# A change to a kernel

A Trainium2 kernel in raw Bass. Each change is traced through the code before it is run; then its result is given, and at the end why.

## The inputs

The reference program's inputs, by name, type and shape:

~~~text
x: float32 [8, 256, 1024]
ctx_4096: float32 [8, 256, 1024]
mask_1x1xSxS2_bk0: bool [1, 1, 256, 256]
g_xattn: float32 [1]
g_ffn: float32 [1]
L0_xattn_Wq: float32 [1024, 4096]
L0_xattn_Wk: float32 [1024, 1024]
L0_xattn_Wv: float32 [1024, 1024]
L0_xattn_Wo: float32 [4096, 1024]
L0_ffn_W_base: float32 [1024, 1024]
L0_ffn_b_base: float32 [1024]
L0_ffn_W_gate: float32 [8, 1024]
L0_ffn_W_thr: float32 [1, 1024]
L0_ffn_b_thr: float32 [1]
L0_ffn_A: float32 [8, 16, 1024]
L0_ffn_B: float32 [8, 1024, 16]
~~~

## The kernel

This version passes the check below. Parts that the changes do not touch are left out, as marked.

~~~python
import concourse.bass as bass
from concourse import mybir
from contextlib import ExitStack
F32 = mybir.dt.float32
F32R = mybir.dt.float32r
F16 = mybir.dt.float16
U8 = mybir.dt.uint8
ALU = mybir.AluOpType
ACT = mybir.ActivationFunctionType
AX = mybir.AxisListType.X
P = 128
NB, S, D = 8, 256, 1024
HQ, HK, DH = 32, 8, 128
GQ = HQ // HK
ROWS = NB * S
PAIR = 2 * S
NP = ROWS // PAIR
TP = PAIR // P
DC = D // P
# ... lines 20 to 31 left out
HS = 16.0
BS = 8.0
PAIRS_PER_HALF = 2
# ... lines 35 to 40 stand in the diff
        return
    eng.wait_ge(sem, value)
def build(nc, x, ctx, mask, g_xattn, g_ffn, wq, wk, wv, wo, w_base, b_base, w_gate, w_thr, b_thr, a_dn, b_up,
          tables, out):
    x_rows = x.rearrange("b s d -> (b s) d")
    ctx_rows = ctx.rearrange("b s d -> (b s) d")
# ... lines 47 to 49 left out
    v_scr = nc.dram_tensor("v_scr", (HK, NP, P, TP * 2 * DH), F16, kind="Internal").ap()
    xn_scr = nc.dram_tensor("xn_scr", (NP, P, 2 * DC * PAIR), F16, kind="Internal").ap()
    x1_scr = nc.dram_tensor("x1_scr", (ROWS, D), F32, kind="Internal").ap()
    with ExitStack() as whole:
        def sem(name):
            return whole.enter_context(nc.semaphore(name))
        def sb(stack, name, shape, dt):
            return stack.enter_context(nc.sbuf_tensor(name, shape, dt))
        bank = [whole.enter_context(nc.psum_tensor(f"bank{i}", [P, 512], F32)) for i in range(8)]
        tab = sb(whole, "tab", [P, 2 * S + P], F32)
        cos_k, sin_k, ident = tab[:, 0:S], tab[:, S:2 * S], tab[:, 2 * S:2 * S + P]
        cos_q = sb(whole, "cos_q", [P, S], F32)
        sin_q = sb(whole, "sin_q", [P, S], F32)
# ... lines 63 to 68 left out
        ph1 = ExitStack()
        wk_hi = sb(ph1, "wk_hi", [P, DC, D], F16)
        wk_lo = sb(ph1, "wk_lo", [P, DC, D], F16)
        ctx_raw = sb(ph1, "ctx_raw", [P, TP, D], F32)
        x_raw = sb(ph1, "x_raw", [P, TP, D], F32)
        wv_hi = sb(ph1, "wv_hi", [P, DC, D], F16)
        wv_lo = sb(ph1, "wv_lo", [P, DC, D], F16)
        ct_hi = sb(ph1, "ct_hi", [P, DC, PAIR], F16)
        ct_lo = sb(ph1, "ct_lo", [P, DC, PAIR], F16)
        xst = sb(ph1, "xst", [P, 2, DC, PAIR], F16)
        NST1 = 3
# ... lines 80 to 86 stand in the diff
        mask_u8 = sb(ph1, "mask_u8", [P, 2, S], U8)
        mask_f = sb(ph1, "mask_f", [P, 2, S], F32)
        row_any = sb(ph1, "row_any", [P, 2, 2], F32)
        row_wide = sb(ph1, "row_wide", [P, 2, P], F32)
        ones_w = sb(ph1, "ones_w", [P, P], F32)
        ph1.close()
        ph2 = ExitStack()
        xn = sb(ph2, "xn", [P, PAIRS_PER_HALF, 2, DC, PAIR], F16)
# ... lines 95 to 97 left out
        q_s = sb(ph2, "q_s", [P, 2, PAIR], F16)
        qa = sb(ph2, "qa", [P, PAIR], F32)
        qb = sb(ph2, "qb", [P, PAIR], F32)
# ... lines 101 to 111 left out
        wq_s, wo_s = (wq_even, wq_odd), (wo_even, wo_odd)
# ... lines 113 to 121 left out
        stats3 = sb(ph3, "stats3", [P, 2, 12], F32)
        mv3 = sb(ph3, "mv3", [P, 2, 16], F32)
        thr_bias = sb(ph3, "thr_bias", [P, 8], F32)
        sb(ph3, "gap_small", [P, 1600], F32)
        NX = 4
        x1t = sb(ph3, "x1t", [P, NX, D], F32)
# ... lines 128 to 135 left out
        xn2 = sb(ph3, "xn2", [P, 2, D], F32)
# ... lines 137 to 149 left out
        ctx_in = [sem(f"ctx_in{t}") for t in range(TP)]
        x_in = [sem(f"x_in{t}") for t in range(TP)]
        wst1_in = [sem(f"wst1_in{t}") for t in range(NST1)]
        wk_hi_set = sem("wk_hi_set")
        wk_lo_set = sem("wk_lo_set")
        wv_hi_set = sem("wv_hi_set")
        wv_scaled = sem("wv_scaled")
        wv_lo_set = sem("wv_lo_set")
        tr_done = sem("tr_done")
# ... lines 159 to 162 left out
        kr_a = sem("kr_a")
        kr_read = sem("kr_read")
        k_roped = sem("k_roped")
        k_hi = sem("k_hi")
        k_lo = sem("k_lo")
        v_hi = sem("v_hi")
        v_lo = sem("v_lo")
        ln1_stat = sem("ln1_stat")
        ln1_rstd = sem("ln1_rstd")
        ln1 = sem("ln1")
        mhalf_set = sem("mhalf_set")
        k_out = [sem("k_out0"), sem("k_out1")]
        v_out = sem("v_out")
        xn_out = sem("xn_out")
        wst2_in = [sem("wst2_in0"), sem("wst2_in1")]
        w_hi = sem("w_hi")
        w_lo = sem("w_lo")
        kv_in = [sem("kv_in0"), sem("kv_in1")]
        xn_in = [sem("xn_in0"), sem("xn_in1")]
        y_in = [sem("y_in0"), sem("y_in1")]
        y_out = [sem("y_out0"), sem("y_out1")]
        q_done = sem("q_done")
        q_a = sem("q_a")
        q_read = sem("q_read")
        q_roped = sem("q_roped")
        q_hi = sem("q_hi")
        q_lo = sem("q_lo")
        logits_done = sem("logits_done")
# ... lines 191 to 217 left out
        ln3_stat = sem("ln3_stat")
        ln3_rstd = sem("ln3_rstd")
        ln3 = sem("ln3")
# ... lines 221 to 233 left out
        NTR1 = 2 * DC * NP
        def transposes(more):
            order = []
# ... lines 237 to 246 stand in the diff
        def weight_banks():
            n = 0
            for f in range(2):
# ... lines 250 to 264 left out
        def _(sp):
            sp.dma_start(tab[:, :], tables).then_inc(tab_in, 16)
            for t in range(TP):
                sp.dma_start(ctx_raw[:, t, :], ctx_rows[t * P:(t + 1) * P, :]).then_inc(ctx_in[t], 16)
# ... lines 269 to 293 stand in the diff
                sp.dma_start(k_scr[g, q, :, :], kst[:, g % 2, :, :].rearrange("p a t -> p (a t)")
                             ).then_inc(k_out[g % 2], 16)
            def store_xn(q, more):
                sp.wait_ge(tr_lo, after_bank(q, more, "x", 7))
                sp.dma_start(xn_scr[q, :, :], xst[:, :, :, :].rearrange("p a c t -> p (a c t)")).then_inc(xn_out, 16)
            def store_v(q):
# ... lines 300 to 310 stand in the diff
                            sp.wait_ge(tr_done, after_bank(q, True, "x", 7))
                            sp.dma_start(x_raw[:, r, :], x_rows[bass.ds(q * PAIR + PAIR + r * P, P), :]
                                         ).then_inc(x_in[r], 16)
                    if more_ctx:
                        sp.wait_ge(tr_done, after_bank(q, True, "ctx", 2 * t + 1))
                        sp.dma_start(ctx_raw[:, t, :], ctx_rows[bass.ds(q * PAIR + 2 * PAIR + t * P, P), :]
                                     ).then_inc(ctx_in[t], 16)
                store_xn(q, True)
                store_v(q)
            pair_io(0, True)
            with sp.Fori(1, NP - 2) as q:
                pair_io(q, True)
# ... lines 323 to 328 stand in the diff
                if j < 4:
                    src = wq[2 * j * P:(2 * j + 2) * P, bass.ds(g * GQ * DH, GQ * DH)].rearrange(
                        "(c p) n -> p c n", p=P)
                    dst = wst2[:, j % 2, :].rearrange("p (c n) -> p c n", c=2)
                else:
                    src = wo[bass.ds(g * GQ * DH + (j - 4) * DH, P), :]
                    dst = wst2[:, j % 2, :]
                sp.dma_start(dst, src).then_inc(wst2_in[j % 2], 16)
# ... lines 337 to 341 left out
            def load_xn(b, half):
                sp.dma_start(xn[:, b, :, :, :].rearrange("p a c t -> p (a c t)"),
                             xn_scr[half * PAIRS_PER_HALF + b, :, :]).then_inc(xn_in[b], 16)
# ... lines 345 to 347 left out
            def load_y(b, half):
                sp.dma_start(y[:, b, :, :], y_rows(x_rows, b, half)).then_inc(y_in[b], 16)
            def store_y(b, half):
                sp.dma_start(y_rows(x1_scr, b, half), y[:, b, :, :]).then_inc(y_out[b], 16)
            sp.wait_ge(k_done, HK * NP)
# ... lines 353 to 383 stand in the diff
                    if turn and u == 5:
                        sp.wait_ge(q_done, 8 * it + 4)
                        load_xn(0, 1)
                    if isinstance(it, int) and it == HK:
                        if u == 1:
                            sp.wait_ge(q_done, 8 * it)
                            load_xn(1, 1)
                            for k in range(2):
                                sp.wait_ge(y_added[k], 8 * it - LAG)
# ... lines 393 to 396 left out
                        if u == 5:
                            for k in range(2):
                                sp.wait_ge(y_added[k], 8 * it)
# ... lines 400 to 414 left out
            def load_x1(i, slot):
                sp.dma_start(x1t[:, slot, :], x1_scr[bass.ds(i * P, P), :]).then_inc(x1_in[slot], 16)
            sp.wait_ge(w_lo, 8 * NIT)
            sp.wait_ge(q_done, NSTEP - GQ)
# ... lines 419 to 422 left out
            sp.wait_ge(q_done, NSTEP)
# ... lines 424 to 454 left out
        def _(pool):
            nc.gpsimd.memset(mhalf[:, :], -0.5).then_inc(mhalf_set, 1)
            pool.wait_ge(mhalf_set, 1)
# ... lines 458 to 477 stand in the diff
                    pool.wait_ge(exp_done, 2 * s + b + 1)
                    e_b = e_t[:, b, :, :].rearrange("p k t -> p (k t)")
                    nc.gpsimd.tensor_tensor(e_b, e_b, mask_t[:, :], ALU.mult).then_inc(masked, 1)
                    pool.wait_ge(masked, 2 * s + b + 1)
                    at_least(pool, esum_lo, s)
# ... lines 483 to 495 left out
            def biased(i, u):
                pool.wait_ge(ln3, i + 1)
                nc.gpsimd.tensor_tensor(x1t[:, u, :], x1t[:, u, :], bias_row[:, :], ALU.add).then_inc(x1_biased, 1)
# ... lines 499 to 507 left out
        def _(act):
            act.wait_ge(g_in, 32)
            nc.scalar.activation(gates[:, 2:4], gates[:, 0:2], ACT.Tanh).then_inc(tanh_g, 1)
            def bank_hi(n, par, dst):
                act.wait_ge(tr_done, n + 1)
                src = bank[par][:, :]
                if len(dst.shape) == 3:
                    src = src.rearrange("p (a b) -> p a b", a=dst.shape[1])
                nc.scalar.activation(dst, src, ACT.Copy).then_inc(tr_hi, 1)
# ... lines 517 to 530 stand in the diff
                    at_least(act, q_done, 8 * it if not isinstance(it, int) or it > 0 else 0)
                    dst = wq_s[par][:, 0, 2 * j:2 * j + 2, :].rearrange("p c n -> p (c n)")
                else:
# ... lines 534 to 547 stand in the diff
                        t, f = divmod(m, 2)
                        if kind == "ctx":
                            act.wait_ge(v_done, 2 * TP * q + 2 * (t + 1))
                            bank_hi(DC + 16 * q + k, k % 2, ct_hi[:, 4 * f:4 * f + 4, t * P:(t + 1) * P])
                        else:
                            at_least(act, xn_out, 16 * q)
                            bank_hi(DC + 16 * q + k, k % 2, xst[:, 0, m, :])
                    if v == 2 * TP:
                        continue
                    if not more:
                        split_piece(v, v, 0, 0)
                    t, f = divmod(v, 2)
                    act.wait_ge(v_done, 2 * TP * q + v + 1)
                    at_least(act, v_out, 16 * q)
                    nc.scalar.activation(vst[:, 4 * f:4 * f + 4, t, 0, :],
                                         bank[4 + v % 2][:, :].rearrange("p (g d) -> p g d", g=4),
                                         ACT.Copy, scale=VS / WS).then_inc(v_hi, 1)
            pair(0, True)
# ... lines 566 to 581 stand in the diff
            def steps(it, par, first=False, last=False):
                for u in range(SPI):
                    s = SPI * it + u
                    for b in range(2):
                        act.wait_ge(logits_done, 2 * s + b + 1)
# ... lines 587 to 593 left out
                        nc.scalar.activation(e_b, e_b, ACT.Exp, scale=MAX_ATTN).then_inc(exp_done, 1)
                    if first and u == GQ:
                        act.wait_ge(xn_out, 16 * NP)
# ... lines 597 to 603 stand in the diff
                    at_least(act, den_done, s)
                    nc.scalar.activation(esum_r[:, 0, :], esum[:, :], ACT.Copy).then_inc(esum_hi, 1)
                    if not (last and u == SPI - 1):
                        q_high(s + 1)
                    for b in range(2):
                        act.wait_ge(weighted, 2 * s + b + 1)
                        at_least(act, av_done, s)
                        nc.scalar.activation(w_s[:, 0, b, :, :], e_t[:, b, :, :], ACT.Copy).then_inc(p_hi, 1)
# ... lines 612 to 617 left out
            def bank3_hi(n, dst, src, scale=1.0):
                act.wait_ge(tr3_done, n + 1)
                nc.scalar.activation(dst, src, ACT.Copy, scale=scale).then_inc(tr3_hi, 1)
            act.wait_ge(q_done, NSTEP)
# ... lines 622 to 630 left out
            def tile(i, par, more):
# ... lines 632 to 640 left out
                nc.scalar.activation(hwt[:, 0, :], bank[7][:, 0:P], ACT.Copy).then_inc(hwt_hi, 1)
# ... lines 642 to 649 left out
        def _(dve):
# ... lines 651 to 657 left out
            def bank_lo(n, par, dst, hi):
                dve.wait_ge(tr_hi, n + 1)
                src = bank[par][:, :]
                if len(dst.shape) == 3:
                    src = src.rearrange("p (a b) -> p a b", a=dst.shape[1])
                nc.vector.tensor_tensor(dst, src, hi, ALU.subtract).then_inc(tr_lo, 1)
            for m in range(DC):
# ... lines 665 to 676 stand in the diff
                    hi, lo = (wq_s[par][:, k, 2 * j:2 * j + 2, :].rearrange("p c n -> p (c n)") for k in range(2))
                else:
                    hi, lo = (wo_s[par][:, k, j - 4, :] for k in range(2))
                nc.vector.scalar_tensor_tensor(lo, wst2[:, j % 2, :], WS, hi, ALU.mult, ALU.subtract
                                               ).then_inc(w_lo, 1)
# ... lines 682 to 688 left out
            def masks_and_gates():
# ... lines 690 to 692 left out
                link(nc.vector.tensor_tensor(cos_q[:, :], bank[7][:, 0:S], cos_k, ALU.mult))
                link(nc.vector.tensor_tensor(sin_q[:, :], bank[7][:, 0:S], sin_k, ALU.mult))
                dve.wait_ge(tanh_g, 1)
# ... lines 696 to 702 stand in the diff
                groups = st.rearrange("p (g k) -> p g k", k=3)
                dve.wait_ge(stat, 8 * n + 1)
                nc.vector.tensor_reduce(m[:, 1:2], groups[:, :, 1], AX, ALU.add).then_inc(stat, 1)
                dve.wait_ge(stat, 8 * n + 2)
                nc.vector.tensor_scalar(m[:, 0:1], m[:, 1:2], 0.25, None, ALU.mult).then_inc(stat, 1)
                dve.wait_ge(stat, 8 * n + 3)
                nc.vector.tensor_scalar(m[:, 4:8], groups[:, :, 1], m[:, 0:1], None, ALU.subtract).then_inc(stat, 1)
                dve.wait_ge(stat, 8 * n + 4)
                nc.vector.scalar_tensor_tensor(m[:, 8:12], m[:, 4:8], D / 4.0, m[:, 4:8], ALU.mult, ALU.mult
                                               ).then_inc(stat, 1)
                dve.wait_ge(stat, 8 * n + 5)
                nc.vector.tensor_tensor(m[:, 12:16], m[:, 8:12], groups[:, :, 2], ALU.add).then_inc(stat, 1)
                dve.wait_ge(stat, 8 * n + 6)
# ... lines 716 to 726 stand in the diff
                half = [P // 2, 2, S]
                lo, hi = slice(0, P // 2), slice(P // 2, P)
                nc.vector.tensor_tensor(ra[:, :].rearrange(two, b=2), src[:, :].rearrange(two, b=2),
                                        cos.unsqueeze(1).broadcast_to(wide), ALU.mult).then_inc(a_set, 1)
                nc.vector.tensor_tensor(rb[lo, :].rearrange(two, b=2), src[hi, :].rearrange(two, b=2),
                                        sin[hi, :].unsqueeze(1).broadcast_to(half), ALU.mult)
                nc.vector.tensor_tensor(rb[hi, :].rearrange(two, b=2), src[lo, :].rearrange(two, b=2),
                                        sin[lo, :].unsqueeze(1).broadcast_to(half), ALU.mult).then_inc(b_set, 1)
# ... lines 735 to 753 stand in the diff
                        t, f = divmod(m, 2)
                        cols = (slice(None), slice(4 * f, 4 * f + 4), slice(t * P, (t + 1) * P))
                        if kind == "ctx":
                            bank_lo(DC + 16 * q + k, k % 2, ct_lo[cols], ct_hi[cols])
                        else:
                            bank_lo(DC + 16 * q + k, k % 2, xst[:, 1, m, :], xst[:, 0, m, :])
                    if v == 2 * TP:
                        continue
                    if not more:
                        split_piece(v, v, 0)
                    t, f = divmod(v, 2)
                    dve.wait_ge(v_hi, 2 * TP * q + v + 1)
                    nc.vector.scalar_tensor_tensor(
                        vst[:, 4 * f:4 * f + 4, t, 1, :], bank[4 + v % 2][:, :].rearrange("p (g d) -> p g d", g=4),
                        VS / WS, vst[:, 4 * f:4 * f + 4, t, 0, :], ALU.mult, ALU.subtract).then_inc(v_lo, 1)
            pair(0, True)
            masks_and_gates()
# ... lines 771 to 783 stand in the diff
                                               o_s[:, pb, ph, 0, :], ALU.mult, ALU.subtract).then_inc(o_lo, 1)
            def add_y(s, yb, t, k, half):
                dve.wait_ge(y_done[k], s - LAG + 1)
                dve.wait_ge(y_in[yb], 16 * (1 + half))
# ... lines 788 to 795 stand in the diff
                    b_now, h = divmod(u, GQ)
                    lagged = not (first and u < GQ)
                    half = it // HK if b_now == 1 else ((it - 1) // HK if lagged else 0)
                    if not last:
                        split_piece(8 * it + 8 + u, u, 1 - par)
# ... lines 801 to 824 left out
                    for b in range(2):
                        dve.wait_ge(p_hi, 2 * s + b + 1)
                        nc.vector.tensor_tensor(w_s[:, 1, b, :, :], e_t[:, b, :, :], w_s[:, 0, b, :, :],
                                                ALU.subtract).then_inc(p_lo, 1)
# ... lines 829 to 834 left out
            steps(NIT - 1, 1, last=True)
            o_low(NSTEP - 1, PAIRS_PER_HALF - 1, GQ - 1)
# ... lines 837 to 843 stand in the diff
            banks = list(weight_banks())
            def banks_beside(k):
                for i in beside(k):
                    n, hi, lo, src, scale = banks[i]
                    bank3_lo(n, lo, hi, src, scale)
# ... lines 849 to 864 left out
            def output(i, slot, par):
# ... lines 866 to 868 left out
                for f in range(2):
                    dve.wait_ge(ffn_done, 2 * i + f + 1)
                    cols = slice(512 * f, 512 * f + 512)
                    nc.vector.scalar_tensor_tensor(out_t[:, par, cols], bank[2 * par + f][:, :], gates[:, 5:6],
                                                   x1t[:, slot, cols], ALU.mult, ALU.add).then_inc(out_set, 1)
# ... lines 874 to 927 left out
        def _(pe):
            mm = nc.tensor.matmul
            def three(dst, st_hi, st_lo, mv_hi, mv_lo, start, stop):
                mm(dst, st_hi, mv_hi, start=start, stop=False)
                mm(dst, st_hi, mv_lo, start=False, stop=False)
                return mm(dst, st_lo, mv_hi, start=False, stop=stop)
            def transpose4(done, dst, srcs):
                for k, src in enumerate(srcs):
                    i = nc.tensor.transpose(dst[:, k * P:(k + 1) * P], src, ident)
                i.then_inc(done, 1)
# ... lines 938 to 941 left out
            for m in range(DC):
                t, f = divmod(m, 2)
                pe.wait_ge(ctx_in[t], 16)
                ctx_bank(m, m % 2, t, f)
            def mask_banks():
# ... lines 947 to 950 left out
                                                mask_f[:, k, c * P:(c + 1) * P], ident)
                i.then_inc(mask_tr, 1)
# ... lines 953 to 962 stand in the diff
                    for c in range(DC):
                        w = slice(g * DH, (g + 1) * DH)
                        i = three(bank[2 + g % 2][:, :], wk_hi[:, c, w], wk_lo[:, c, w], ct_hi[:, c, :],
                                  ct_lo[:, c, :], c == 0, c == DC - 1)
# ... lines 967 to 972 stand in the diff
                        t, f = divmod(m, 2)
                        n = DC + 16 * q + k
                        if kind == "ctx":
                            pe.wait_ge(ctx_in[t], 16 * (q + 2))
                            ctx_bank(n, k % 2, t, f)
                        else:
                            pe.wait_ge(tr_lo, n - 1)
                            transpose4(tr_done, bank[k % 2], [x_raw[:, t, m * P:(m + 1) * P] for t in range(TP)])
                    if v == 2 * TP:
                        continue
                    t, f = divmod(v, 2)
                    if v < 2:
                        pe.wait_ge(wv_lo_set, 4 + 4 * v)
                    at_least(pe, v_lo, 2 * TP * q + max(v - 1, 0))
                    for c in range(DC):
                        r, w = slice(t * P, (t + 1) * P), slice(f * 512, (f + 1) * 512)
                        i = three(bank[4 + v % 2][:, :], ct_hi[:, c, r], ct_lo[:, c, r], wv_hi[:, c, w],
                                  wv_lo[:, c, w], c == 0, c == DC - 1)
                    i.then_inc(v_done, 1)
            pair(0, True)
            mask_banks()
# ... lines 994 to 1008 stand in the diff
                    pe.wait_ge(p_hi, 2 * p + b + 1)
                    pe.wait_ge(p_lo, 2 * p + b + 1)
# ... lines 1011 to 1015 left out
            def wo_part(s, ob, par, t, k):
                at_least(pe, y_added[k], s - LAG)
                rows, cols = slice(t * P, (t + 1) * P), slice(512 * k, 512 * k + 512)
                for h in range(GQ):
# ... lines 1020 to 1030 stand in the diff
            pe.wait_ge(ones_set, 1)
            def steps(it, par, first=False, last=False):
                for u in range(SPI):
                    s = SPI * it + u
# ... lines 1035 to 1037 left out
                    if h == 0:
                        pe.wait_ge(kv_in[b_now], 32 * (it + 1))
                    pe.wait_ge(q_hi, s + 1)
                    pe.wait_ge(q_lo, s + 1)
                    for b in range(2):
# ... lines 1043 to 1048 left out
                        i.then_inc(logits_done, 1)
# ... lines 1050 to 1052 left out
                    if not ends:
                        if nu == 0:
                            pe.wait_ge(w_lo, 8 * it + 8 + 4)
                        if nh == 0:
                            pe.wait_ge(xn_in[nb], 16 * (1 + ((it + 1) // HK if nu == 0 else it // HK)))
# ... lines 1058 to 1063 left out
                    if lagged:
                        if h == 0:
                            pe.wait_ge(w_lo, 8 * (it + 1) if b_now == 1 else 8 * it)
# ... lines 1067 to 1110 left out
            def xt_banks(i, par):
                pe.wait_ge(ln3, i + 1)
# ... lines 1113 to 1119 left out
            def tile(i, par, more):
# ... lines 1121 to 1128 left out
                for f in range(2):
                    at_least(pe, out_set, 2 * i - 3 + f if not (isinstance(i, int) and i < 2) else 0)
                    cols = slice(512 * f, 512 * f + 512)
# ... lines 1132 to 1139 left out
                for f in range(2):
                    cols = slice(512 * f, 512 * f + 512)
# ... lines 1142 to 1162 left out
def kernel(**inputs):
# ... lines 1164 to 1168 left out
    def give(name, a):
        arrays[name] = a
        args.append(nc.dram_tensor(name, a.shape, mybir.dt.from_np(a.dtype), kind="ExternalInput").ap())
# ... lines 1172 to 1178 left out
~~~

## The check

Each version is built for the chip and then run in the instruction-level simulator with its race detector on. The run must end, and the outputs must be finite and agree with the reference within bounds. A version can fail by a data race, a semaphore race, a deadlock, NaN or inf, wrong values, a read of memory that it has not written, or a refusal by the build. The simulator fills memory that was never written with NaN and refuses most reads of bytes that still belong to an earlier tile.

## Change 1, to the kernel above

~~~diff
--- before.py
+++ after.py
@@ -35,6 +35,7 @@
 NIT = 2 * HK
 SPI = PAIRS_PER_HALF * GQ
 NSTEP = NIT * SPI
+FIRST_Q = 2 * TP - 1
 LAG = GQ
 def at_least(eng, sem, value):
     if isinstance(value, int) and value <= 0:
@@ -80,7 +81,7 @@
         wst1 = sb(ph1, "wst1", [P, NST1, D], F32)
         kst = sb(ph1, "kst", [P, 2, 2, PAIR], F16)
         vst = sb(ph1, "vst", [P, HK, TP, 2, DH], F16)
-        ka = sb(ph1, "ka", [P, PAIR], F32)
+        ka = sb(ph1, "ka", [P, 2, PAIR], F32)
         kb = sb(ph1, "kb", [P, PAIR], F32)
         stats = sb(ph1, "stats", [P, TP, 12], F32)
         mv = sb(ph1, "mv", [P, TP, 16], F32)
@@ -237,10 +238,16 @@
             for v in range(2 * TP):
                 if more and v >= 2:
                     order.append((v, "ctx", v - 2))
-                order.append((v, "x", v))
+                order.append((v if more else v // 2, "x", v))
             if more:
                 order += [(2 * TP, "ctx", 6), (2 * TP, "ctx", 7)]
             return list(enumerate(order))
+        def first_pieces(g):
+            return [range(3, 5), range(5, 7), range(7, 9), range(9, 11), range(11, 13), range(13, 14), range(14, 15),
+                    range(15, 16)][g]
+        def norm_slots(q):
+            first = isinstance(q, int) and q == 0
+            return [(3 + t if first else 2 * t, t) for t in range(TP)]
         def after_bank(q, more, kind, which):
             return DC + 16 * q + 1 + [k for k, (_, a, b) in transposes(more) if (a, b) == (kind, which)][0]
         NTR3W = 2 * DC + DC + 2
@@ -269,25 +276,21 @@
             sp.dma_start(mask_u8[:, :, :], mask_rows).then_inc(mask_in, 16)
             sp.dma_start(gates[:, 0:1], g_xattn.partition_broadcast(P)).then_inc(g_in, 16)
             sp.dma_start(gates[:, 1:2], g_ffn.partition_broadcast(P)).then_inc(g_in, 16)
-            def load_w(n, src):
+            def load_w(n):
                 f, j = divmod(n % 8, 4)
                 if n >= NST1:
                     if n - NST1 < 8:
                         sp.wait_ge(wk_lo_set, n - NST1 + 1)
                     else:
                         sp.wait_ge(wv_lo_set, n - NST1 - 8 + 1)
-                sp.dma_start(wst1[:, n % NST1, :].rearrange("p (c n) -> p c n", c=2),
-                             src[2 * j * P:(2 * j + 2) * P, f * 512:(f + 1) * 512].rearrange(
-                                 "(c p) n -> p c n", p=P)).then_inc(wst1_in[n % NST1], 16)
+                if n < 8:
+                    src, c = wk[:, n * DH:(n + 1) * DH], DC
+                else:
+                    src, c = wv[2 * j * P:(2 * j + 2) * P, f * 512:(f + 1) * 512], 2
+                sp.dma_start(wst1[:, n % NST1, :].rearrange("p (c n) -> p c n", c=c),
+                             src.rearrange("(c p) n -> p c n", p=P)).then_inc(wst1_in[n % NST1], 16)
             for n in range(8):
-                load_w(n, wk)
-            for n in range(8, 8 + NST1):
-                load_w(n, wv)
-            for t in range(TP):
-                sp.dma_start(x_raw[:, t, :], x_rows[t * P:(t + 1) * P, :]).then_inc(x_in[t], 16)
-            for t in range(TP):
-                sp.wait_ge(tr_done, 2 * (t + 1))
-                sp.dma_start(ctx_raw[:, t, :], ctx_rows[PAIR + t * P:PAIR + (t + 1) * P, :]).then_inc(ctx_in[t], 16)
+                load_w(n)
             def store_k(q, g):
                 sp.wait_ge(k_hi, q * HK + g + 1)
                 sp.wait_ge(k_lo, q * HK + g + 1)
@@ -300,11 +303,20 @@
                 sp.wait_ge(v_lo, (q + 1) * 2 * TP)
                 sp.dma_start(v_scr[:, q, :, :].rearrange("g p n -> p g n"),
                              vst[:, :, :, :, :].rearrange("p g t a d -> p g (t a d)")).then_inc(v_out, 16)
+            def load_first(t):
+                sp.dma_start(x_raw[:, t, :], x_rows[t * P:(t + 1) * P, :]).then_inc(x_in[t], 16)
+                load_w(8 + 2 * t)
+                load_w(9 + 2 * t)
+                if t == TP - 1:
+                    sp.wait_ge(tr_done, DC)
+                    for r in range(TP):
+                        sp.dma_start(ctx_raw[:, r, :], ctx_rows[PAIR + r * P:PAIR + (r + 1) * P, :]
+                                     ).then_inc(ctx_in[r], 16)
             def pair_io(q, more_ctx):
                 for g in range(HK):
                     store_k(q, g)
-                    if isinstance(q, int) and q == 0 and 8 + NST1 + g < 16:
-                        load_w(8 + NST1 + g, wv)
+                    if isinstance(q, int) and q == 0 and g < TP:
+                        load_first(g)
                 for t in range(TP):
                     if t == TP - 1:
                         for r in range(TP):
@@ -323,6 +335,11 @@
             pair_io(NP - 2, False)
             for g in range(HK):
                 store_k(NP - 1, g)
+            sp.wait_ge(v_out, 16 * (NP - 1))
+            def store_v_tile(t):
+                sp.wait_ge(v_lo, (NP - 1) * 2 * TP + 2 * (t + 1))
+                sp.dma_start(v_scr[:, NP - 1, :, t * 2 * DH:(t + 1) * 2 * DH].rearrange("g p n -> p g n"),
+                             vst[:, :, t, :, :].rearrange("p g a d -> p g (a d)")).then_inc(v_out, 16)
             def load_piece(n_first, n, g):
                 j = n_first
                 at_least(sp, w_lo, n - 1)
@@ -353,31 +370,40 @@
             sp.wait_ge(xn_out, 32)
             for b in range(PAIRS_PER_HALF):
                 load_xn(b, 0)
-            for j in range(8):
-                load_piece(j, j, 0)
+                for j in range(2 * b, 2 * b + 2):
+                    load_piece(j, j, 0)
+            store_v_tile(0)
+            load_piece(4, 4, 0)
+            store_xn(NP - 1, False)
             sp.wait_ge(tr_done, NTR1)
             for k in range(2):
                 sp.wait_ge(k_out[k], 16 * HK * NP // 2)
-            sp.wait_ge(v_out, 16 * (NP - 1))
             load_kv(0, 0, 0)
-            store_v(NP - 1)
+            store_v_tile(1)
+            load_piece(5, 5, 0)
             load_kv(1, 0, 0)
-            store_xn(NP - 1, False)
+            load_piece(6, 6, 0)
+            store_v_tile(2)
+            for n in range(7, 9):
+                load_piece(n % 8, n, n // 8)
+            store_v_tile(3)
+            load_piece(1, 9, 1)
             sp.wait_ge(v_done, 2 * TP * NP)
             load_y(0, 0)
-            load_y(1, 0)
-            sp.wait_ge(xn_out, 16 * NP)
-            sp.wait_ge(v_out, 16 * NP)
             def loads(it, half, g, turn=False, last=False):
                 for u in range(SPI):
-                    if not last:
+                    if not last and not (isinstance(it, int) and it == 0 and u < 2):
                         load_piece(u, 8 * it + 8 + u, (g + 1) if not turn else 0)
+                    if isinstance(it, int) and it == 0 and u == 4:
+                        load_y(1, 0)
                     if u == 1 and not (isinstance(it, int) and it == 0):
                         sp.wait_ge(av_done, 8 * it)
                         load_kv(1, g, half)
                     if u == 5 and not last:
                         sp.wait_ge(av_done, 8 * it + 4)
                         if turn:
+                            sp.wait_ge(xn_out, 16 * NP)
+                            sp.wait_ge(v_out, 16 * (NP - 1 + TP))
                             load_kv(0, 0, 1)
                         else:
                             load_kv(0, g + 1, half)
@@ -458,20 +484,31 @@
             def inverse_std(stat, rstd, n, m):
                 pool.wait_ge(stat, 8 * n + 8)
                 nc.gpsimd.tensor_tensor(m[:, 3:4], m[:, 2:3], mhalf[:, :], ALU.pow).then_inc(rstd, 1)
-            for n in range(8):
-                f, j = divmod(n, 4)
-                w = wst1[:, (8 + n) % NST1, :]
+            def wv_low(n):
+                f, j = divmod(n - 8, 4)
+                w = wst1[:, n % NST1, :]
                 cols = (slice(None), slice(2 * j, 2 * j + 2), slice(f * 512, (f + 1) * 512))
-                pool.wait_ge(wv_hi_set, n + 1)
+                pool.wait_ge(wv_hi_set, n - 7)
                 nc.gpsimd.tensor_scalar(w, w, WS, 1.0, ALU.mult, ALU.mult).then_inc(wv_scaled, 1)
-                pool.wait_ge(wv_scaled, n + 1)
+                pool.wait_ge(wv_scaled, n - 7)
                 nc.gpsimd.tensor_tensor(wv_lo[cols], w.rearrange("p (c n) -> p c n", c=2), wv_hi[cols], ALU.subtract
                                         ).then_inc(wv_lo_set, 1)
-                if n % 2 == 1:
-                    inverse_std(ln1_stat, ln1_rstd, n // 2, mv[:, n // 2, :])
+            def pair(q):
+                for g in range(HK):
+                    for slot, t in norm_slots(q):
+                        if slot == g:
+                            inverse_std(ln1_stat, ln1_rstd, TP * q + t, mv[:, t, :])
+                    pool.wait_ge(k_hi, HK * q + g + 1)
+                    at_least(pool, k_out[g % 2], 16 * (4 * q + g // 2))
+                    nc.gpsimd.tensor_tensor(kst[:, g % 2, 1, :], ka[:, g % 2, :], kst[:, g % 2, 0, :], ALU.subtract
+                                            ).then_inc(k_lo, 1)
+                    if isinstance(q, int) and q == 0:
+                        for n in first_pieces(g):
+                            if n >= 8:
+                                wv_low(n)
+            pair(0)
             with pool.Fori(1, NP) as q:
-                for t in range(TP):
-                    inverse_std(ln1_stat, ln1_rstd, TP * q + t, mv[:, t, :])
+                pair(q)
             pool.wait_ge(setup_dve, 11)
             def step(s):
                 for b in range(2):
@@ -517,14 +554,17 @@
             for m in range(DC):
                 t, f = divmod(m, 2)
                 bank_hi(m, m % 2, ct_hi[:, 4 * f:4 * f + 4, t * P:(t + 1) * P])
-            def split_w1(n, dst, done):
+            def split_w1(n):
                 f, j = divmod(n % 8, 4)
                 act.wait_ge(wst1_in[n % NST1], 16 * (n // NST1 + 1))
-                nc.scalar.activation(dst[:, 2 * j:2 * j + 2, f * 512:(f + 1) * 512],
-                                     wst1[:, n % NST1, :].rearrange("p (c n) -> p c n", c=2),
+                if n < 8:
+                    dst, c, done = wk_hi[:, :, n * DH:(n + 1) * DH], DC, wk_hi_set
+                else:
+                    dst, c, done = wv_hi[:, 2 * j:2 * j + 2, f * 512:(f + 1) * 512], 2, wv_hi_set
+                nc.scalar.activation(dst, wst1[:, n % NST1, :].rearrange("p (c n) -> p c n", c=c),
                                      ACT.Copy, scale=WS).then_inc(done, 1)
-            for n in range(8):
-                split_w1(n, wk_hi, wk_hi_set)
+            for n in range(NST1):
+                split_w1(n)
             def split_piece(n, j, par, it):
                 act.wait_ge(wst2_in[j % 2], 16 * (n // 2 + 1))
                 if j < 4:
@@ -534,14 +574,21 @@
                     at_least(act, y_done[1], 8 * it if not isinstance(it, int) or it > 0 else 0)
                     dst = wo_s[par][:, 0, j - 4, :]
                 nc.scalar.activation(dst, wst2[:, j % 2, :], ACT.Copy, scale=WS).then_inc(w_hi, 1)
+            def q_high(n):
+                act.wait_ge(q_roped, n + 1)
+                at_least(act, logits_done, 2 * n)
+                nc.scalar.activation(q_s[:, 0, :], qa[:, :], ACT.Copy).then_inc(q_hi, 1)
             def pair(q, more):
                 for g in range(HK):
                     act.wait_ge(k_roped, HK * q + g + 1)
                     at_least(act, k_out[g % 2], 16 * (4 * q + g // 2))
-                    nc.scalar.activation(kst[:, g % 2, 0, :], ka[:, :], ACT.Copy).then_inc(k_hi, 1)
+                    nc.scalar.activation(kst[:, g % 2, 0, :], ka[:, g % 2, :], ACT.Copy).then_inc(k_hi, 1)
                     if isinstance(q, int) and q == 0:
-                        split_w1(8 + g, wv_hi, wv_hi_set)
+                        for n in first_pieces(g):
+                            split_w1(n)
                 for v in range(2 * TP + 1):
+                    if not more and v == FIRST_Q + 1:
+                        q_high(0)
                     for k, (slot, kind, m) in transposes(more):
                         if slot != v:
                             continue
@@ -566,16 +613,11 @@
             with act.Fori(1, NP - 1) as q:
                 pair(q, True)
             pair(NP - 1, False)
-            def q_high(n):
-                act.wait_ge(q_roped, n + 1)
-                at_least(act, logits_done, 2 * n)
-                nc.scalar.activation(q_s[:, 0, :], qa[:, :], ACT.Copy).then_inc(q_hi, 1)
             def o_high(p, pb, ph):
                 act.wait_ge(av_done, p + 1)
                 at_least(act, y_done[1], p + 1 - LAG)
                 nc.scalar.activation(o_s[:, pb, ph, 0, :], bank[5][:, :], ACT.Copy, scale=OS / (PS * VS)
                                      ).then_inc(o_hi, 1)
-            q_high(0)
             act.wait_ge(wv_lo_set, 8)
             for k in range(2):
                 act.wait_ge(k_out[k], 16 * HK * NP // 2)
@@ -597,7 +639,7 @@
                     if not last:
                         split_piece(8 * it + 8 + u, u, 1 - par, it)
                     if first and u == 1:
-                        act.wait_ge(v_out, 16 * NP)
+                        act.wait_ge(v_out, 16 * (NP - 1 + TP))
                     if not (first and u == 0):
                         o_high(s - 1, ((u - 1) % SPI) // GQ, (u - 1) % GQ)
                     act.wait_ge(esum_done, 2 * s + 2)
@@ -665,12 +707,13 @@
                 t, f = divmod(m, 2)
                 cols = (slice(None), slice(4 * f, 4 * f + 4), slice(t * P, (t + 1) * P))
                 bank_lo(m, m % 2, ct_lo[cols], ct_hi[cols])
-            for n in range(8):
-                f, j = divmod(n, 4)
+            def wk_low(n):
                 dve.wait_ge(wk_hi_set, n + 1)
-                cols = (slice(None), slice(2 * j, 2 * j + 2), slice(f * 512, (f + 1) * 512))
-                nc.vector.scalar_tensor_tensor(wk_lo[cols], wst1[:, n % NST1, :].rearrange("p (c n) -> p c n", c=2),
+                cols = (slice(None), slice(None), slice(n * DH, (n + 1) * DH))
+                nc.vector.scalar_tensor_tensor(wk_lo[cols], wst1[:, n % NST1, :].rearrange("p (c n) -> p c n", c=DC),
                                                WS, wk_hi[cols], ALU.mult, ALU.subtract).then_inc(wk_lo_set, 1)
+            for n in range(NST1):
+                wk_low(n)
             def split_piece(n, j, par):
                 dve.wait_ge(w_hi, n + 1)
                 if j < 4:
@@ -696,7 +739,7 @@
                 link(nc.vector.tensor_scalar(gates[:, 4:5], gates[:, 2:3], 1.0 / (OS * WS), None, ALU.mult))
                 link(nc.vector.tensor_scalar(gates[:, 5:6], gates[:, 3:4], 1.0 / WS, None, ALU.mult))
             dve.wait_ge(tab_in, 16)
-            def layernorm(stat, rstd, done, n, src, dst, st, m):
+            def statistics(stat, n, src, st, m):
                 for k in range(2):
                     i = nc.vector.bn_stats(st[:, 6 * k:6 * k + 6], src[:, 512 * k:512 * k + 512])
                 i.then_inc(stat, 1)
@@ -716,11 +759,16 @@
                 nc.vector.tensor_reduce(m[:, 1:2], m[:, 12:16], AX, ALU.add).then_inc(stat, 1)
                 dve.wait_ge(stat, 8 * n + 7)
                 nc.vector.tensor_scalar(m[:, 2:3], m[:, 1:2], 1.0 / D, EPS, ALU.mult, ALU.add).then_inc(stat, 1)
+            def normalise(rstd, done, n, src, dst, m):
                 dve.wait_ge(rstd, n + 1)
                 nc.vector.tensor_scalar(dst, src, m[:, 0:1], m[:, 3:4], ALU.subtract, ALU.mult).then_inc(done, 1)
-            def norm_x(q, t):
-                dve.wait_ge(x_in[t], 16 * (q + 1))
-                layernorm(ln1_stat, ln1_rstd, ln1, TP * q + t, x_raw[:, t, :], x_raw[:, t, :], stats[:, t, :], mv[:, t, :])
+            def norm_x(q, g):
+                for slot, t in norm_slots(q):
+                    if slot == g:
+                        dve.wait_ge(x_in[t], 16 * (q + 1))
+                        statistics(ln1_stat, TP * q + t, x_raw[:, t, :], stats[:, t, :], mv[:, t, :])
+                    if slot == g - 1:
+                        normalise(ln1_rstd, ln1, TP * q + t, x_raw[:, t, :], x_raw[:, t, :], mv[:, t, :])
             def rope(src, ra, rb, cos, sin, a_set, b_set, summed, n):
                 two = "p (b t) -> p b t"
                 wide = [P, 2, S]
@@ -735,19 +783,30 @@
                 dve.wait_ge(a_set, n + 1)
                 dve.wait_ge(b_set, n + 1)
                 nc.vector.tensor_tensor(ra[:, :], ra[:, :], rb[:, :], ALU.add).then_inc(summed, 1)
+            def rope_q(n, qbank):
+                dve.wait_ge(q_done, n + 1)
+                at_least(dve, q_lo, n)
+                rope(bank[qbank], qa, qb, cos_q[:, :], sin_q[:, :], q_a, q_read, q_roped, n)
+            def q_low(n):
+                dve.wait_ge(q_hi, n + 1)
+                nc.vector.tensor_tensor(q_s[:, 1, :], qa[:, :], q_s[:, 0, :], ALU.subtract).then_inc(q_lo, 1)
+            def first_q():
+                rope_q(0, 2)
+                q_low(0)
             def pair(q, more):
                 for g in range(HK):
                     n = HK * q + g
+                    norm_x(q, g)
                     dve.wait_ge(k_done, n + 1)
-                    at_least(dve, k_lo, n)
-                    rope(bank[2 + g % 2], ka, kb, cos_k, sin_k, kr_a, kr_read, k_roped, n)
-                    dve.wait_ge(k_hi, n + 1)
-                    at_least(dve, k_out[g % 2], 16 * (4 * q + g // 2))
-                    nc.vector.tensor_tensor(kst[:, g % 2, 1, :], ka[:, :], kst[:, g % 2, 0, :], ALU.subtract
-                                            ).then_inc(k_lo, 1)
-                    if g % 2 == 1:
-                        norm_x(q, g // 2)
+                    at_least(dve, k_lo, HK * q + g - 1)
+                    rope(bank[2 + g % 2], ka[:, g % 2, :], kb, cos_k, sin_k, kr_a, kr_read, k_roped, n)
+                    if isinstance(q, int) and q == 0:
+                        for m in first_pieces(g):
+                            if m < 8:
+                                wk_low(m)
                 for v in range(2 * TP + 1):
+                    if not more and v == FIRST_Q + 1:
+                        first_q()
                     for k, (slot, kind, m) in transposes(more):
                         if slot != v:
                             continue
@@ -771,13 +830,6 @@
             with dve.Fori(1, NP - 1) as q:
                 pair(q, True)
             pair(NP - 1, False)
-            def rope_q(n, qbank):
-                dve.wait_ge(q_done, n + 1)
-                at_least(dve, q_lo, n)
-                rope(bank[qbank], qa, qb, cos_q[:, :], sin_q[:, :], q_a, q_read, q_roped, n)
-            def q_low(n):
-                dve.wait_ge(q_hi, n + 1)
-                nc.vector.tensor_tensor(q_s[:, 1, :], qa[:, :], q_s[:, 0, :], ALU.subtract).then_inc(q_lo, 1)
             def o_low(p, pb, ph):
                 dve.wait_ge(o_hi, p + 1)
                 nc.vector.scalar_tensor_tensor(o_s[:, pb, ph, 1, :], bank[5][:, :], OS / (PS * VS),
@@ -788,8 +840,6 @@
                 y_p = y[:, yb, t, 512 * k:512 * k + 512]
                 nc.vector.scalar_tensor_tensor(y_p, bank[6 + k][:, :], gates[:, 4:5], y_p, ALU.mult, ALU.add
                                                ).then_inc(y_added[k], 1)
-            rope_q(0, 2)
-            q_low(0)
             def steps(it, par, first=False, last=False):
                 for u in range(SPI):
                     s = SPI * it + u
@@ -837,7 +887,8 @@
             def norm_tile(i, slot, par):
                 dve.wait_ge(x1_in[slot], 16 * (i // NX + 1))
                 at_least(dve, tr3_done, NTR3W + 2 * (i - 1) if not (isinstance(i, int) and i < 2) else 0)
-                layernorm(ln3_stat, ln3_rstd, ln3, i, x1t[:, slot, :], xn2[:, par, :], stats3[:, par, :], mv3[:, par, :])
+                statistics(ln3_stat, i, x1t[:, slot, :], stats3[:, par, :], mv3[:, par, :])
+                normalise(ln3_rstd, ln3, i, x1t[:, slot, :], xn2[:, par, :], mv3[:, par, :])
             def bank3_lo(n, dst, hi, src, scale=1.0):
                 dve.wait_ge(tr3_hi, n + 1)
                 nc.vector.scalar_tensor_tensor(dst, src, scale, hi, ALU.mult, ALU.subtract).then_inc(tr3_lo, 1)
@@ -953,10 +1004,25 @@
                 for k in range(2):
                     i = nc.tensor.transpose(bank[7][:, k * P:(k + 1) * P], row_wide[:, k, :], ident)
                 i.then_inc(mask_tr, 1)
+            def q_part(n, qbank, par, b, h, part):
+                if part == 0:
+                    at_least(pe, q_read, n - 1)
+                cols = slice(h * DH, (h + 1) * DH)
+                for c in range(4 * part, 4 * part + 4):
+                    i = three(bank[qbank][:, :], wq_s[par][:, 0, c, cols], wq_s[par][:, 1, c, cols],
+                              xn[:, b, 0, c, :], xn[:, b, 1, c, :], c == 0, c == DC - 1)
+                if part == 1:
+                    i.then_inc(q_done, 1)
+            def first_q():
+                pe.wait_ge(w_lo, 4)
+                pe.wait_ge(xn_in[0], 16)
+                pe.wait_ge(kr_read, HK * NP)
+                q_part(0, 2, 0, 0, 0, 0)
+                q_part(0, 2, 0, 0, 0, 1)
             def pair(q, more):
                 for g in range(HK):
-                    if g % 4 == 0:
-                        pe.wait_ge(wk_lo_set, 4 + g)
+                    if isinstance(q, int) and q == 0:
+                        pe.wait_ge(wk_lo_set, g + 1)
                     if g == 0:
                         pe.wait_ge(tr_lo, DC + 16 * q)
                     at_least(pe, kr_read, HK * q + max(g - 1, 0))
@@ -967,6 +1033,8 @@
                     i.then_inc(k_done, 1)
                 pe.wait_ge(ln1, TP * (q + 1))
                 for v in range(2 * TP + 1):
+                    if not more and v == FIRST_Q:
+                        first_q()
                     for k, (slot, kind, m) in transposes(more):
                         if slot != v:
                             continue
@@ -994,15 +1062,6 @@
             with pe.Fori(1, NP - 1) as q:
                 pair(q, True)
             pair(NP - 1, False)
-            def q_part(n, qbank, par, b, h, part):
-                if part == 0:
-                    at_least(pe, q_read, n - 1)
-                cols = slice(h * DH, (h + 1) * DH)
-                for c in range(4 * part, 4 * part + 4):
-                    i = three(bank[qbank][:, :], wq_s[par][:, 0, c, cols], wq_s[par][:, 1, c, cols],
-                              xn[:, b, 0, c, :], xn[:, b, 1, c, :], c == 0, c == DC - 1)
-                if part == 1:
-                    i.then_inc(q_done, 1)
             def av(p, pb):
                 at_least(pe, o_lo, p)
                 for b in range(2):
@@ -1020,11 +1079,6 @@
                     i = three(bank[6 + k][:, :], o_s[:, ob, h, 0, rows], o_s[:, ob, h, 1, rows],
                               wo_s[par][:, 0, h, cols], wo_s[par][:, 1, h, cols], h == 0, h == GQ - 1)
                 i.then_inc(y_done[k], 1)
-            pe.wait_ge(w_lo, 4)
-            pe.wait_ge(xn_in[0], 16)
-            pe.wait_ge(kr_read, HK * NP)
-            q_part(0, 2, 0, 0, 0, 0)
-            q_part(0, 2, 0, 0, 0, 1)
             pe.wait_ge(tr_lo, NTR1)
             pe.wait_ge(v_lo, 2 * TP * NP)
             pe.wait_ge(setup_dve, 13)
~~~

### Trace

1. The hunks, in diff order:
- `FIRST_Q = 7`. `ka` becomes `[P, 2, PAIR]` while `kb` stays single, so later ph1 buffers move by 2048 bytes.
- `transposes(False)` packs x banks two per slot. `first_pieces` and `norm_slots` are new.
- SP: wk loads go by 128-column head, wv/x loads move into `load_first`, the last V store is split by tile, and pieces, kv, y and xn stores are reordered. The `v_out` total changes.
- Pool: `wv_low` is interleaved, and K low (`k_lo`) moves here from DVE.
- ACT: `split_w1` is interleaved, and `q_high(0)` moves to v=8.
- DVE: `wk_low` by head, layernorm cut in two, `first_q` at v=8.
- PE: `wk_lo_set` is waited per head, and `first_q` comes before V part 7.

2. Shapes of the wk pieces. `wk[:, n*DH:(n+1)*DH]` is 1024 x 128, viewed as `p c n` with c=8, so 8*128 = 1024 floats fill one wst1 slot exactly. ACT writes `wk_hi[:, :, n*DH:...]`, DVE writes the same columns of wk_lo, and PE head g reads them after `wk_lo_set >= g+1`. The heads match.

3. Do the three wst1 slots deadlock in pair 0?
- `load_w(3..7)` wait wk_lo 1..5. `wk_low(0..2)` run before the K loop, and 3,4 after rope 0, whose matmul needs only wk_lo 1.
- SP then passes `store_k(0,0)`. `load_w(8)` and `(9)` wait wk_lo 6 and 7, made after rope 1.
- At g=1, `load_w(10)` waits wk_lo 8 (after rope 2) and `load_w(11)` waits wv_lo 1, which Pool makes at g=2 from piece 8, already loaded.
- At g=2, 12 and 13 wait wv_lo 2 and 3: Pool at g=3, pieces 9 and 10 loaded.
- At g=3, 14 and 15 wait wv_lo 4 and 5: Pool at g=4, pieces 11 and 12 loaded.

ACT's pieces per head (3-4, 5-6, 7-8, 9-10, 11-12, 13, 14, 15) are each loaded by then. At g=4, `k_hi` needs `k_out[0] >= 32`; `store_k(0,2)` precedes `load_first(2)`. No cycle appears. Slot reuse follows the last reader, because `wk_low` waits for ACT's `wk_hi_set` and `wv_lo_set` follows the in-place scale.

4. Layernorm in slots. In pair 0, statistics of t fall at g=3..6 and x_raw t is loaded at SP g=t. Pool's `inverse_std` comes before its wait for `k_hi` of that g; DVE normalises at g+1. Later pairs use g=0,2,4,6 and normalise at 1,3,5,7. All four finish in the K loop, and PE holds at `ln1, TP*(q+1)`. The next pair's x loads do not need that pair's K work, so DVE's earlier wait at g=0 can be met.

5. `ka`. Rope n writes `ka[:, g % 2, :]` after `k_lo >= n-1`, which is Pool's read of rope n-2; Pool waited for `k_hi`, so ACT's read is done too. Pool's f32/f16 subtract has all operands in SBUF and is legal there. Its write to `kst[...,1]` waits `k_out[g % 2]`, and SP stores after both `k_hi` and `k_lo`.

6. `kb` has one buffer. Does rope n overwrite it while the sum of rope n-1 still reads it? The old `k_lo >= n` followed that sum; the new `n-1` covers only the sum of n-2. At q=0, g=7, DVE runs normalise of t=3, whose `ln1_rstd` wait predates Pool's `k_hi` for head 6. No semaphore therefore covers the sum of head 6.

Engine order has to carry it. The `ra` multiply reads PSUM from partition 0; the next, `rb[lo, :]`, reads `src[hi, :]` from partition 64. The Trainium skill's VectorE page models an instruction whose PSUM input starts in a different quadrant from the previous PSUM read as held until every earlier Vector instruction has finished. `rb[hi]` moves back to quadrant 0 and is held as well. On that model the write comes after the sum. It remains the thinnest ordering, since a detector counting only semaphores would see this pair.

7. Last pair, SP order against the others:
- Pieces 2,3 wait w_lo 1,2 (v=0,1). V tile 0 waits for v=1. Piece 4 waits w_lo 3 (v=2).
- `store_xn` waits for x7, in slot 3, where DVE takes it before piece 3.
- V tile 1 waits for v=3, piece 5 w_lo 4, piece 6 w_lo 5, V tile 2 v=5, piece 7 w_lo 6, piece 8 w_lo 7.
- V tile 3 waits for v=7, piece 9 w_lo 8.

PE at v=7 enters `first_q` needing w_lo 4 and `xn_in[0]`, both earlier. ACT and DVE reach v=8 after V part 7. Everything moves forward. `loads` skips u<2 at it=0, so pieces 8 and 9 are loaded once.

8. PE's early query writes bank 2, after `kr_read, HK * NP` closes DVE's last K reads. V uses banks 4 and 5, transposes 0 and 1. ACT and DVE do their first query after all V parts, as before, because the last pair has no transposes in slot 8.

9. `v_out`. `sp.wait_ge(v_out, 16 * (NP - 1))` precedes the tile stores, so ACT's wait for 16*(NP-1) cannot be met by a tile's increments. The end value is 16*(NP-1+TP), used in both later waits. `vst[:, :, t, :, :]` merges (a d) at unit stride, and the DRAM slice `t*2*DH` matches the (t a d) order.

10. Removed SP waits. Scratch pair 3 is first read after the turn, where `xn_out, 16 * NP` and the full `v_out` now stand before `load_kv(0, 0, 1)` and the second-half `load_xn`. `load_y(1, 0)` at u=4 comes before any add of pair 1, guarded by `y_in`.

11. Phase overlay. xn covers wk_hi and wk_lo, and SP waits `k_done, HK*NP` first. Pool's last `ka` reads precede `store_k(NP-1, 7)` and so all piece loads. One order is weaker: `load_kv(1, 0, 0)` formerly followed every V part and now follows V tile 1. Whether its buffer covers V operands depends on left-out allocations; `load_kv(0)` never had the V wait. That stays open. ph1 comes to about 174.5 KB on top of the `whole` tensors, still within the limit.

12. Weighing. Counts, slots and queue orders agree, and no certain fault was found. The riskiest new access is the single `kb` rewritten after `k_lo >= n-1`, closed by the held `rb[lo, :]` multiply reading `src[hi, :]`. Next is the earlier `load_kv(1, 0, 0)`. If the forecast is wrong, a data race at one of these two is the likely way. The forecast is a pass.

Verdict before the run: it passes the check (chance of passing: 69 in 100).

### Result

The version failed with a data race.

~~~text
RaceCondition: Single-core race (core 0)
WRITE(kb) without proper synchronization with prior op READ(kb) which is DVE instruction #94, but this WRITE is only synchronized with DVE instructions through #93.
Prior Instruction I-2905 : DVE TensorTensor wait:S[kr_read]>=7 out=[dt.float32@ka_set:[[1024, 128], [1, 512]]] in=[dt.float32@ka_set:[[1024, 128], [1, 512]], dt.float32@kb_set:[[512, 128], [1, 512]]] op=AluOpType.add  update:S[k_roped]++1
Current Instruction I-2911 : DVE TensorTensor out=[dt.float32@kb_set:[[512, 64], [1, 512]]] in=[dt.float32@bank3_set+32768:[[512, 64], [1, 512]], dt.float32@tab_set+41216:[[640, 64], [0, 2], [1, 256]]] op=AluOpType.mult 
~~~

## Trying a fix

Step 6 found this fault: `kr_read` at least 7 marks I-2905, DVE #94, as the sum of head 6. I-2911, reading `bank3`, is the `rb[lo, :]` write of head 7, ordered only through #93. The repair must wait for `k_roped`, in later pairs too.

~~~diff
--- before.py
+++ after.py
@@ -800,4 +800,5 @@
                     dve.wait_ge(k_done, n + 1)
                     at_least(dve, k_lo, HK * q + g - 1)
+                    at_least(dve, k_roped, n)
                     rope(bank[2 + g % 2], ka[:, g % 2, :], kb, cos_k, sin_k, kr_a, kr_read, k_roped, n)
                     if isinstance(q, int) and q == 0:
~~~

Before head n writes `kb`, n sums have incremented `k_roped`, so the sum of head n-1 has finished reading. Those sums precede the wait on DVE, so it cannot deadlock; head 0 skips it. No space, increment or total changes. Pool's K low stays overlapped through the two `ka` buffers. The remaining risk is a second fault behind this one, chiefly the earlier `load_kv(1, 0, 0)` or another last-pair reordering over left-out allocations. Chance of passing: 72 in 100.

The patched version passed the check.

The pass confirms that ordering head n after `k_roped` at n closes the race, with the doubled `ka` and Pool's K low kept; the patched version was not run on a chip. The wait cures the fault and is a little wider than needed: it also holds the `ra` multiply, which does not touch `kb`. No run tested the later pairs' need for it alone. `rope_q` needs no such mend, since `at_least(dve, q_lo, n)` covers its earlier sum.

## Why change 1 failed

The deciding rule comes from the message: DVE program order alone does not count. Before the change, `at_least(dve, k_lo, n)` covered every earlier sum, because `k_lo` came after `k_hi`, which came after ACT's wait on `k_roped`. In pair 0, `wk_low` still covered heads 1 to 3 by accident, and the `stat` waits covered heads 3 to 6.

On a chip, the Trainium skill's VectorE page models `rb[lo, :]` as held, because its PSUM input moves from quadrant 0 to 2, so the sum finishes first. By that model only the checker objects, and the wait replaces undocumented ordering with a semaphore. Not run on a chip.

The trace in hindsight. Step 6 found the exact pair and then closed it with "Engine order has to carry it". It assumed that the race detector credits the held-instruction model. That model describes the chip; the check is the simulator's race detector. The step even noted that "a detector counting only semaphores would see this pair", and step 12 still called the access closed. The printed code pointed the other way: `rope` itself waits `a_set` and `b_set` between DVE instructions, and `statistics` waits `stat` after almost every one, so these same-engine hazards are guarded by semaphores.

The trace's second doubt, the earlier `load_kv(1, 0, 0)`, stands unchanged in the patched version, so it was no fault in this check. In pairs after the first, `statistics` falls at even g, so odd heads from 1 would meet the same gap without the new wait; that was not run.

To carry over. When a change doubles one buffer and relaxes a wait by one turn, check every other buffer that the old wait protected, here the single `kb`. Two Vector instructions that touch the same bytes, at least one of them writing, need a wait or an explicit drain between them for this checker, even where a chip model would hold the second instruction.
